# A change to a kernel

A Trainium2 kernel in raw Bass. Each change is traced through the code before it is run; then its result is given, and at the end why.

## The inputs

The reference program's inputs, by name, type and shape:

~~~text
L0_attn_hidden_states: float32 [4, 512, 256]
L0_attn_Wq: float32 [256, 2048]
L0_attn_Wk: float32 [256, 512]
L0_attn_Wv: float32 [256, 512]
L0_attn_Wo: float32 [2048, 256]
L0_ffn_gate_w: float32 [8, 256]
L0_ffn_w_gate: float32 [8, 256, 176]
L0_ffn_w_up: float32 [8, 256, 176]
L0_ffn_w_down: float32 [8, 176, 256]
~~~

## The kernel

This version passes the check below. Parts that the changes do not touch are left out, as marked.

~~~python
from contextlib import ExitStack
import concourse.bass as bass
from concourse import mybir
F32 = mybir.dt.float32
F32R = mybir.dt.float32r
I32 = mybir.dt.int32
BF16 = mybir.dt.bfloat16
ALU = mybir.AluOpType
ACT = mybir.ActivationFunctionType
AX_X = mybir.AxisListType.X
P128 = 128
B, N, HID = 4, 512, 256
# ... lines 13 to 24 left out
TILES = B * N // P128
TPB = N // P128
PEEL = 7
ROUTE = NG - 8
SETS = ((0, 3 * TPB), (3 * TPB, TILES))
SLOT_TILES = [((b - a) * P128 * 2 + E * (P128 - 1)) // P128 for a, b in SETS]
NT_A, NT_B = SLOT_TILES
NT = NT_A + NT_B
MOST = [b - a for a, b in SETS]
ROW = HID + 2
BODY = slice(0, HID)
# ... lines 36 to 44 left out
def later(eng, sem, value):
    if isinstance(value, int) and value <= 0:
        return
    eng.wait_ge(sem, value)
def tri(c):
    return c * (c + 1) // 2
def layer_kernel(nc, x_rows, x_cols, wqkv, wo_in, wgu, wdn, gate, rope_cos, rope_sin, cmat, cmask, slot_x, plane, out):
    with ExitStack() as ctx:
        def sb(name, shape, dt):
            return ctx.enter_context(nc.sbuf_tensor(name, shape, dt))
        def pb(name, shape):
            return ctx.enter_context(nc.psum_tensor(name, shape, F32))
        def sem(name):
            return ctx.enter_context(nc.semaphore(name))
# ... lines 59 to 68 left out
        acc = sb("acc", [P128, TILES, ROW], F32)
# ... lines 70 to 72 left out
        cm = sb("cm", [P128, 3 * P128 + 2 + MOST[0] + NT_A + TILES * E + TILES], F32)
# ... lines 74 to 80 left out
        fresh = cm[:, fresh_at:fresh_at + TILES * E]
        marks = cm[:, fresh_at + TILES * E:fresh_at + TILES * (E + 1)]
# ... lines 83 to 86 left out
        neghalf = sb("neghalf", [P128, C], F32)
# ... lines 88 to 112 left out
        eg = sb("eg", [P128, 2, 2 * P128 + 2], F32)
        gc = sb("gc", [P128, P128 + 2], F32)
        gl = sb("gl", [P128, D], F32)
        nabs = sb("nabs", [P128, D], F32)
        eabs = sb("eabs", [P128, D], F32)
        lnp = sb("lnp", [P128, D], F32)
        nmx = sb("nmx", [P128, GQ + 1], F32)
        se = sb("se", [P128, GQ + 1], F32)
        rse = sb("rse", [P128, 2, GQ + 1], F32)
        nm = sb("nm", [P128, GQ], F32)
# ... lines 123 to 131 stand in the diff
        rank = sb("rank", [P128, TILES, E], F32)
        small = sb("small", [P128, TPB], F32)
        rk1 = sb("rk1", [P128, TPB * E * E], F32)
        rk2 = sb("rk2", [P128, TPB * E * E], F32)
        x1T = sb("x1T", [P128, 4 * P128], F32)
        picked = sb("picked", [P128, TILES * E], F32)
        run = sb("run", [P128, TILES * E], F32)
        before = sb("before", [P128, TILES * E], F32)
        place = sb("place", [P128, MOST[0] * E + E], F32)
        slot = sb("slot", [P128, MOST[0] * E], F32)
        onehot = sb("onehot", [P128, 2, MOST[0] * E], F32)
        part = sb("part", [P128, MOST[0] * E], F32)
        nb = sb("nb", [P128, E], F32)
        upto = sb("upto", [P128, E], F32)
        base = sb("base", [P128, E], F32)
        base128 = sb("base128", [P128, E], F32)
        tef = sb("tef", [P128, NT], F32)
        te = sb("te", [P128, NT], I32)
        back = sb("back", [P128, NT], I32)
        backf = sb("backf", [P128, 2], F32)
        slotf = sb("slotf", [P128, 2, TILES], F32)
# ... lines 153 to 159 stand in the diff
        eqkf = eqk[:, :, :].rearrange("p a b -> p (a b)")
        rpf = rp[:, :, :].rearrange("p a b -> p (a b)")
        xg = qkvf[:, 0:4 * ROW].rearrange("p (a n) -> p a n", a=4)
        xT = rqT[:, :].rearrange("p (a n) -> p a n", a=2)
        sg = qd[:, :, 0:F]
        hbuf = rp[:, :, 0:2 * P128]
        hT = am[:, :].rearrange("p (a n) -> p a n", a=2)
        yo = eqkf[:, 0:YO * HID].rearrange("p (a n) -> p a n", a=YO)
        yg = prf.rearrange("p (a r n) -> p a r n", a=4, r=2)
        xTB = qdT[:, :, :].rearrange("p a b -> p (a b)")
# ... lines 170 to 175 left out
        s_w0 = [sem("s_w0a"), sem("s_w0b")]
        s_wor = sem("s_wor")
        s_sphi, s_splo = sem("s_sphi"), sem("s_splo")
        s_job = [sem("s_job0"), sem("s_job1")]
        s_jhi, s_jlo = sem("s_jhi"), sem("s_jlo")
        s_cst, s_xin, s_tab = (sem(n) for n in ("s_cst", "s_xin", "s_tab"))
        s_xr = [sem("s_xr0"), sem("s_xr1")]
        s_xhs, s_xls = sem("s_xhs"), sem("s_xls")
        s_proj, s_cp, s_mx, s_eq, s_na, s_ea, s_ln = (sem(n) for n in ("s_proj", "s_cp", "s_mx", "s_eq", "s_na", "s_ea", "s_ln"))
        s_re, s_gl, s_rt, s_rp = (sem(n) for n in ("s_re", "s_gl", "s_rt", "s_rp"))
        s_g, s_gc, s_eg, s_qd, s_wf = (sem(n) for n in ("s_g", "s_gc", "s_eg", "s_qd", "s_wf"))
        s_trq, s_trd, s_trk, s_rqT, s_rql, s_qdT, s_kT = (sem(n) for n in ("s_trq", "s_trd", "s_trk", "s_rqT", "s_rql", "s_qdT", "s_kT"))
        s_sc, s_nm, s_exp, s_rl, s_pn = (sem(n) for n in ("s_sc", "s_nm", "s_exp", "s_rl", "s_pn"))
        s_at, s_am, s_pt, s_wta, s_wtd = (sem(n) for n in ("s_at", "s_am", "s_pt", "s_wta", "s_wtd"))
        s_v, s_o, s_kv, s_kvr, s_U, s_oT, s_oTl, s_op, s_acc = (sem(n) for n in ("s_v", "s_o", "s_kv", "s_kvr", "s_U", "s_oT", "s_oTl", "s_op", "s_acc"))
        s_bn, s_ve, s_rs = ([None] + [sem(f"{n}{i}") for i in (1, 2)] for n in ("s_bn", "s_ve", "s_rs"))
        s_x1a, s_gate = sem("s_x1a"), sem("s_gate")
        s_ro, s_xt, s_xe, s_lgm, s_lgc, s_lx, s_pe = (sem(n) for n in ("s_ro", "s_xt", "s_xe", "s_lgm", "s_lgc", "s_lx", "s_pe"))
        s_pick, s_pf, s_pfc, s_te, s_sl, s_wt = (sem(n) for n in ("s_pick", "s_pf", "s_pfc", "s_te", "s_sl", "s_wt"))
        s_zf, s_guw, s_dnw = (sem(n) for n in ("s_zf", "s_guw", "s_dnw"))
        s_sent = [sem("s_sent0"), sem("s_sent1")]
        s_xg = [sem(f"s_xg{i}") for i in range(4)]
        s_tx, s_xT, s_gu, s_sg, s_h = (sem(n) for n in ("s_tx", "s_xT", "s_gu", "s_sg", "s_h"))
# ... lines 199 to 204 stand in the diff
        wv_hi = w_hi[:, :].rearrange("p (v n) -> p v n", v=KV)
        wv_lo = w_lo[:, :].rearrange("p (v n) -> p v n", v=KV)
        def proj_jobs(v):
            return [(wqkv[:, v, a:a + WJOB], wv_hi[:, v, a:a + WJOB], wv_lo[:, v, a:a + WJOB]) for a in (0, WJOB)]
        wo_jobs = [(wo_in[:, a:b], wo_hi[:, a:b], wo_lo[:, a:b]) for a, b in
                   ((a, min(a + WJOB, H * HID)) for a in range(H * HID // 2, H * HID, WJOB))]
        jobs = proj_jobs(1) + proj_jobs(2) + wo_jobs[0:2] + proj_jobs(3) + wo_jobs[2:]
        n_attn = len(jobs)
        def jobs_of(g, c):
            u = C * g + c
            return () if u == 1 else (0, 1) if u == 0 else (u,) if u < n_attn else ()
        PROJ_NEEDS = {0: 2, 1: 4, 2: 8}
# ... lines 217 to 228 stand in the diff
            return stage[:, j % 2, 0:jobs[j][0].shape[1]]
        GU_IN = {18: (0, 2), 22: (2, 4), 26: (4, 6), 30: (6, 8)}
        DN_IN = {18: (0, 3), 22: (3, 6), 26: (6, 8)}
        def last_kv(e, width):
            return min((width * (e + 1) - 1) // (KT2 * QKV), KV - 1)
        def expert_cols(t, e, a, b):
            return t[:, bass.ds(e, 1), a:b].rearrange("p o n -> p (o n)")
        def slot_rows(t, q):
            if q < NT_A:
                return t[0][q * P128:(q + 1) * P128, :]
# ... lines 239 to 241 left out
        def wq_cols(t, kv, k, a, b):
# ... lines 243 to 245 left out
            return v[:, bass.ds(kv, 1), k, a:b].rearrange("p o n -> p (o n)")
# ... lines 247 to 255 left out
        def acc_tile(g, c):
            t = tile_of(g, c)
            if isinstance(t, int):
                return acc[:, t, BODY]
            return acc[:, bass.ds(t, 1), BODY].rearrange("p o n -> p (o n)")
# ... lines 261 to 264 left out
        def _(sp):
            def load_x(g, c):
                t = x_tile(g, c)
                later(sp, s_xls, t - 1)
                sp.dma_start(xraw[:, c % 2, :, :], x_cols.rearrange("(k p) t -> p k t", p=P128)[:, :, t * P128:(t + 1) * P128]) \
                    .then_inc(s_xr[c % 2], 16)
            def load_job(j):
                later(sp, s_jlo, j - 1)
                sp.dma_start(job_stage(j), jobs[j][0]).then_inc(s_job[j % 2], 16)
            load_x(0, 0)
            for i in range(KT2):
                sp.dma_start(prf[:, i * QKV:(i + 1) * QKV], wqkv[:, 0, i * QKV:(i + 1) * QKV]).then_inc(s_w0[i], 16)
            load_x(0, 1)
            sp.dma_start(cos[:, :, :], rope_cos).then_inc(s_cst, 16)
            sp.dma_start(sin[:, :, :], rope_sin).then_inc(s_cst, 16)
            sp.dma_start(cm[:, :], cmat).then_inc(s_cst, 16)
            sp.dma_start(maskb[:, :, :], cmask).then_inc(s_cst, 16)
            sp.dma_start(wTf, wo_in[:, 0:2048]).then_inc(s_wor, 16)
            sp.wait_ge(s_proj, 1)
# ... lines 284 to 287 left out
            sp.dma_start(acc[:, :, BODY], x_rows.rearrange("(t p) n -> p t n", p=P128)).then_inc(s_xin, 16)
            for j in range(2, n_attn):
                load_job(j)
            sp.dma_start(gate_w[:, :], gate).then_inc(s_gate, 16)
            for c in range(C):
                load_x(KV - 1, c + 4)
            def load_experts(k):
                for e in range(*GU_IN.get(k, (0, 0))):
                    sp.wait_ge(s_proj, C * (NG - KV + last_kv(e, GUW) + 1))
                    sp.dma_start(gu_w[:, e, :], wgu[:, e, :]).then_inc(s_guw, 16)
                for e in range(*DN_IN.get(k, (0, 0))):
                    sp.wait_ge(s_proj, C * (NG - KV + last_kv(e, DNW) + 1))
                    sp.dma_start(dn_w[:, e, :], wdn[:, e, :]).then_inc(s_dnw, 16)
            def clear_slots(s, a, b):
                sp.dma_start(slot_x[s].rearrange("(n p) d -> p n d", p=P128)[:, a:b, :],
                             zero[:, :].rearrange("p (o n) -> p o n", o=1).to_broadcast([P128, b - a, ROW])).then_inc(s_zf, 16)
            def load_slots(q):
                if q == 0:
                    sp.wait_ge(s_sent[0], 16 * 2 * MOST[0])
                    sp.wait_ge(s_v, NU - 2)
                    sp.wait_ge(s_rp, NU - 2)
                    sp.wait_ge(s_gl, NU - 2)
                if q == NT_A:
                    sp.wait_ge(s_sent[1], 16 * 2 * MOST[1])
                later(sp, s_tx, q - 3)
                later(sp, s_back, q - 3)
                sp.dma_start(xg[:, q % 4, :], slot_rows(slot_x, q)).then_inc(s_xg[q % 4], 16)
            def load_rows(t):
                if t == 0 or t == SETS[1][0]:
                    for i in range(YO):
                        sp.wait_ge(s_y[i], stored(NT_A if t == 0 else NT, i))
                later(sp, s_cb, t - 3)
                sp.dma_start(yg[:, t % 4, :, :], plane.rearrange("(r m) n -> m r n", r=2)[t * P128:(t + 1) * P128]).then_inc(s_yg[t % 4], 16)
            sp.wait_ge(s_tab, 2)
            clears = [(0, 0, NT_A // 3), (0, NT_A // 3, 2 * NT_A // 3), (0, 2 * NT_A // 3, NT_A), (1, 0, NT_B)]
            for g in range(PEEL, NG):
                for c in range(C):
                    k = C * (g - ROUTE) + c
                    if renews(g):
                        load_x(g, c + 4)
                    if 0 <= k < 4:
                        clear_slots(*clears[k])
                    load_experts(k)
            for q in range(3):
# ... lines 332 to 349 stand in the diff
                u = C * g + c
                cc = c % C
                kv = kv_of(g, c)
                pe.wait_ge(s_xls, x_tile(g, c) + 1)
                later(pe, s_cp, u)
                later(pe, s_rqT, u - 1)
                if c > 2:
                    pe.wait_ge(s_rql, 3 * g + c - 2)
                later(pe, s_qdT, u - 1)
                steps = [(k, x, w) for k in range(KT2) for x, w in ((xs_hi, w_hi), (xs_hi, w_lo), (xs_lo, w_hi))]
                for i, (k, x, w) in enumerate(steps):
                    if between and i == at:
# ... lines 362 to 430 left out
            def output(g, c):
# ... lines 432 to 435 left out
                for i, (h, o, w) in enumerate(steps):
                    a = (kv * GQ + h) * HID
                    r = w[:, a:a + HID] if isinstance(a, int) else w[:, bass.ds(a, HID)]
# ... lines 439 to 466 left out
            def turn_tokens(a, b, to):
                pe.wait_ge(s_x1a, b)
                for i in range(b - a):
                    for k in range(KT2):
                        last = pe.transpose(to[:, (KT2 * i + k) * 128:(KT2 * i + k + 1) * 128],
                                            acc[:, a + i, k * 128:(k + 1) * 128], ident)
# ... lines 473 to 479 left out
            def prefix(s, to):
                a, b = SETS[s][0] * E, SETS[s][1] * E
# ... lines 482 to 487 left out
            def step(g, c, first=False, last=False, k=None):
# ... lines 489 to 494 left out
                if n2:
                    if c == 2 and isinstance(g, int) and g < HEAD:
                        pe.wait_ge(s_jlo, PROJ_NEEDS.get(g, n_attn))
                    if c == 0:
                        project(g, c + 2, lambda: gla_matrix(g, c), at=2)
                    elif c == 1:
                        project(g, c + 2, lambda: gate_sums(g, c + 1), at=4)
# ... lines 502 to 591 left out
            for q in range(1, NT + 2):
                if q + 1 < NT:
                    turn_x(q + 1)
                if q < NT:
# ... lines 596 to 598 left out
                if q - 1 < NT:
# ... lines 600 to 613 left out
        def _(act):
# ... lines 615 to 622 left out
            def exps(g, c):
                u = C * g + c
                n = P128 * (c + 1)
                for h in range(GQ):
                    if h % 2 == 0:
                        act.wait_ge(s_nm, 2 * u + 1 + h // 2)
                    nc.scalar.activation(S[:, h, 0:n], S[:, h, 0:n], ACT.Exp, bias=nm[:, h:h + 1], scale=1.0,
                                         accum_out=ls[:, h:h + 1]).then_inc(s_exp, 1)
            def carry_state(g, c):
# ... lines 632 to 635 left out
                nc.scalar.activation(U[:, :], Ut[:, :], ACT.Copy, scale=eg[:, c % 2, 128:129]).then_inc(s_U, 1)
                if c < C - 1:
                    act.wait_ge(s_U, 3 * g + c)
                    nc.scalar.activation(Us[:, :], U[:, :], ACT.Copy, scale=eg[:, c % 2, 129:130]).then_inc(s_us, 1)
            def exp_gates(g, c):
# ... lines 641 to 644 left out
                nc.scalar.activation(eg[:, par, 0:w], gc[:, 0:w], ACT.Exp, scale=1.0 / GATE_NORM).then_inc(s_eg, 1)
                nc.scalar.activation(eg[:, par, 130:258], gc[:, 0:128], ACT.Exp, scale=-1.0 / GATE_NORM).then_inc(s_eg, 1)
# ... lines 647 to 651 left out
            def features(g, c):
# ... lines 653 to 657 left out
                for h in range(GQ + 1):
                    last = nc.scalar.activation(eqk[:, par, h * 128:(h + 1) * 128], qkv[:, c % C, h * 128:(h + 1) * 128],
                                                ACT.Exp, bias=nmx[:, h:h + 1], scale=1.0, accum_out=se[:, h:h + 1])
                last.then_inc(s_eq, 1)
            def gate_logs(g, c):
# ... lines 663 to 666 left out
                nc.scalar.activation(eabs[:, :], nabs[:, :], ACT.Exp, scale=-1.0).then_inc(s_ea, 1)
                act.wait_ge(s_ea, u + 1)
                later(act, s_gl, u)
                nc.scalar.activation(lnp[:, :], eabs[:, :], ACT.Ln, bias=1.0).then_inc(s_ln, 1)
# ... lines 671 to 726 left out
            def x_out(q):
                act.wait_ge(s_tx, q + 1)
                nc.scalar.copy(xT[:, q % 2, :], PR[:, (q % 2) * 512:(q % 2) * 512 + 256]).then_inc(s_xT, 1)
            def silu(q):
                act.wait_ge(s_gu, q + 1)
                nc.scalar.activation(sg[:, q % 2, :], S[:, q % 2, 0:F], ACT.Silu).then_inc(s_sg, 1)
            def h_out(q):
                act.wait_ge(s_th, q + 1)
                nc.scalar.copy(hT[:, q % 2, :], S[:, 2 + q % 2, 0:256]).then_inc(s_hT, 1)
            def y_out(q):
# ... lines 737 to 746 stand in the diff
            act.preload_act_table_set("natural_log_exp_and_others")
            for i in range(KT2):
                act.wait_ge(s_w0[i], 16)
                nc.scalar.copy(w_hi[:, i * QKV:(i + 1) * QKV], prf[:, i * QKV:(i + 1) * QKV]).then_inc(s_sphi, 1)
            copy_out(0, 0)
            gate_logs(0, 0)
            features(0, 0)
            copy_out(0, 1)
            exp_gates(0, 0)
            features(0, 1)
# ... lines 757 to 776 left out
            for q in range(1, NT + 2):
                if q >= 2:
                    h_out(q - 2)
                if q + 1 < NT:
                    x_out(q + 1)
                if q < NT:
                    silu(q)
                if q >= 2:
                    y_out(q - 2)
                if q == 6:
                    tokens_out(12, xTB[:, 0:512], MS[:, :])
                if q == 7:
# ... lines 789 to 800 stand in the diff
                return t.rearrange("p (h d) -> p h d", d=128)
            def o_low(g, c):
                dve.wait_ge(s_oT, C * g + c + 1)
                nc.vector.tensor_tensor(oT_lo[:, :], OA[:, :], oT_hi[:, :].bitcast(F32), ALU.subtract).then_inc(s_oTl, 1)
            def score_max(g, c, pair):
                u = C * g + c
                n = P128 * (c + 1)
                dve.wait_ge(s_sc, 2 * u + 1 + pair)
                later(dve, s_exp, 4 * u)
                nc.vector.tensor_reduce(nm[:, 2 * pair:2 * pair + 2], S[:, 2 * pair:2 * pair + 2, 0:n], AX_X, ALU.max,
                                        negate=True).then_inc(s_nm, 1)
            def mask_gla(g, c):
                u = C * g + c
                dve.wait_ge(s_at, u + 1)
                nc.vector.tensor_tensor(exp_view(am[:, :]), exp_view(OA[:, :]),
                                        keep.rearrange("p (o t) -> p o t", o=1).to_broadcast([P128, GQ, P128]),
                                        ALU.mult).then_inc(s_am, 1)
            def update_state(g, c):
# ... lines 819 to 823 left out
                if c == 1:
                    nc.vector.tensor_scalar(Ut[:, :], MS[:, 384:512], into, None, ALU.mult).then_inc(s_kvr, 1)
                else:
                    dve.wait_ge(s_us, 2 * g + c - 1)
                    nc.vector.scalar_tensor_tensor(out=Ut[:, :], in0=MS[:, 384:512], scalar=into, in1=Us[:, :],
                                                   op0=ALU.mult, op1=ALU.add).then_inc(s_kvr, 1)
            def normalise(g, c, pair):
# ... lines 831 to 836 left out
                h = slice(2 * pair, 2 * pair + 2)
                nc.vector.tensor_tensor(pr[:, h, 0:n], S[:, h, 0:n], rl[:, h].rearrange("p (h o) -> p h o", o=1)
                                        .to_broadcast([P128, 2, n]), ALU.mult).then_inc(s_pn, 1)
# ... lines 840 to 845 left out
            def decay(g, c):
# ... lines 847 to 853 left out
                for h in range(GQ + 1):
                    e = eg[:, par, 0:128] if h < GQ else eg[:, par, 130:258]
                    done = nc.vector.scalar_tensor_tensor(out=qd[:, par, h * 128:(h + 1) * 128],
                                                          in0=eqk[:, par, h * 128:(h + 1) * 128],
                                                          scalar=rse[:, par, h:h + 1], in1=e, op0=ALU.mult, op1=ALU.mult)
                    if h >= GQ - 1:
                        done.then_inc(s_qd, 1)
            def add_output(g, c):
# ... lines 862 to 864 left out
                nc.vector.scalar_tensor_tensor(out=a, in0=MS[:, 0:HID], scalar=0.5, in1=a, op0=ALU.mult,
# ... lines 866 to 878 left out
            def wo_low(i):
                dve.wait_ge(s_sphi, i + 3)
                a = slice(i * 1024, (i + 1) * 1024)
                nc.vector.tensor_tensor(wo_lo[:, a], wTf[:, a], wo_hi[:, a].bitcast(F32), ALU.subtract).then_inc(s_splo, 1)
            def k_out(g, c):
# ... lines 884 to 887 left out
                a = slice((c % C) * 128, (c % C + 1) * 128)
# ... lines 889 to 893 left out
                nc.vector.tensor_tensor(KT_lo[:, a], MS[:, 0:128], KT_hi[:, a].bitcast(F32), ALU.subtract).then_inc(s_kT, 1)
            def q_low(g, c):
                u = C * g + c
                if c % C:
                    dve.wait_ge(s_rqT, u + 1)
                    nc.vector.tensor_tensor(rq_lo[:, :], PR[:, 0:512], rq_hi[:, :].bitcast(F32), ALU.subtract).then_inc(s_rql, 1)
# ... lines 900 to 905 left out
            def gate_out(g, c):
# ... lines 907 to 909 left out
                nc.vector.scalar_tensor_tensor(out=gl[:, :], in0=qkv[:, c % C, 512:640], scalar=0.0, in1=lnp[:, :],
                                               op0=ALU.min, op1=ALU.subtract).then_inc(s_gl, 1)
# ... lines 912 to 916 left out
            def norm_stats(which, t):
                nc.vector.bn_stats(st[which][:, t % TPB, :], acc[:, t, BODY]).then_inc(s_bn[which], 1)
            def moments(t):
                norm_stats(1, t)
                later(dve, s_x1a, t - TPB + 1)
                dve.wait_ge(s_bn[1], 2 * t + 1)
                nc.vector.bn_aggr(mv[1][:, t % TPB, :], st[1][:, t % TPB, :]).then_inc(s_bn[1], 1)
                dve.wait_ge(s_bn[1], 2 * t + 2)
                nc.vector.tensor_scalar(ve[1][:, t % TPB:t % TPB + 1], mv[1][:, t % TPB, 1:2], EPS, None, ALU.add).then_inc(s_ve[1], 1)
# ... lines 926 to 928 left out
            def of_set(t, s):
                a, b = SETS[s][0] * E, SETS[s][1] * E
# ... lines 931 to 935 left out
            def compare(n, count):
# ... lines 937 to 940 left out
                nc.vector.tensor_tensor(lx[:, :, :], l, small[:, :].rearrange("p (a o) -> p a o", o=1)
                                        .to_broadcast([P128, TPB, E]), ALU.subtract).then_inc(s_lx, 1)
# ... lines 943 to 948 left out
            def route_rank(n):
                r1, r2 = router_of(n)
                link(nc.vector.tensor_tensor(r2, r2, tri8[:, :, :].rearrange("p (o e) f -> p o e f", o=1)
                                             .to_broadcast([P128, TPB, E, E]), ALU.mult))
# ... lines 953 to 956 left out
                t0 = TPB * n - SETS[s][0]
                link(nc.vector.tensor_scalar(of_set(picked, s)[:, t0:t0 + TPB, :], ranks, 2.0, None, ALU.is_lt))
            def count_before(s):
                a, b = SETS[s][0] * E, SETS[s][1] * E
                link(nc.vector.tensor_tensor_scan(run[:, a:b], fresh[:, a:b], picked[:, a:b], 0.0, ALU.mult, ALU.add))
                nc.vector.tensor_tensor(before[:, a:b], run[:, a:b], picked[:, a:b], ALU.subtract).then_inc(s_pick, 1)
# ... lines 963 to 966 left out
            def slot_bases(s):
                m = MOST[s]
                dve.wait_ge(s_pfc, s + 1)
                total = place[:, m * E:m * E + E]
                cmp = rk1[:, 0:E * m].rearrange("p (e j) -> p e j", e=E)
                link(nc.vector.tensor_tensor(cmp, total.rearrange("p (e o) -> p e o", o=1).to_broadcast([P128, E, m]),
                                             cm[:, steps_at:steps_at + m].rearrange("p (o j) -> p o j", o=1)
                                             .to_broadcast([P128, E, m]), ALU.is_gt))
                link(nc.vector.tensor_reduce(nb[:, :], cmp, AX_X, ALU.add))
# ... lines 976 to 983 stand in the diff
                at = rk2[:, 0:nt * E].rearrange("p (i e) -> p i e", e=E)
                link(nc.vector.tensor_tensor(at, cm[:, tile_at:tile_at + nt].rearrange("p (i o) -> p i o", o=1)
                                             .to_broadcast([P128, nt, E]),
                                             base[:, :].rearrange("p (o e) -> p o e", o=1).to_broadcast([P128, nt, E]), ALU.is_ge))
                link(nc.vector.tensor_reduce(tef[:, tile0:tile0 + nt], at, AX_X, ALU.add))
                nc.vector.tensor_scalar(te[:, tile0:tile0 + nt], tef[:, tile0:tile0 + nt], -1.0, None, ALU.add).then_inc(s_te, 1)
            def slots(s, r):
                a, b = SETS[s]
                m = MOST[s]
# ... lines 993 to 1000 left out
                if r == 0:
                    link(nc.vector.tensor_tensor(prod, one, cm[:, tile_at + 1:tile_at + 1 + E].rearrange("p (o e) -> p o e", o=1)
                                                 .to_broadcast([P128, m, E]), ALU.mult))
                    link(nc.vector.tensor_reduce(acc[:, a:b, ROW - 1], prod, AX_X, ALU.add))
                link(nc.vector.tensor_tensor(prod, one, slot[:, 0:w].rearrange("p (e t) -> p t e", e=E), ALU.mult))
                link(nc.vector.tensor_reduce(slotf[:, r, a:b], prod, AX_X, ALU.add))
                if r == 1:
                    nc.vector.tensor_copy(sloti[:, :, a:b], slotf[:, :, a:b]).then_inc(s_sl, 1)
            def route_weigh(s):
                a, b = SETS[s]
# ... lines 1011 to 1014 left out
                for r in range(2):
                    one = onehot[:, r, 0:w].rearrange("p (t e) -> p t e", e=E)
                    prod = part[:, 0:w].rearrange("p (t e) -> p t e", e=E)
                    link(nc.vector.tensor_tensor(prod, one, pe_[:, a:b, :], ALU.mult))
                    link(nc.vector.tensor_reduce(wts[:, r, a:b], prod, AX_X, ALU.add))
                    link(nc.vector.tensor_tensor(wts[:, r, a:b], wts[:, r, a:b], psum_[:, a:b], ALU.mult))
            def step(g, c, first=False, last=False, k=None):
# ... lines 1022 to 1042 left out
                if k is not None:
                    beside("mid", k)
# ... lines 1045 to 1067 left out
                if k is not None:
                    beside("late", k)
# ... lines 1070 to 1074 left out
            def beside(at, k):
                if at == "mid" and k in STATS_AT:
                    moments(STATS_AT[k])
                if (at, k) in COMPARE_AT:
                    compare(COMPARE_AT[at, k], TPB * (COMPARE_AT[at, k] + 1))
                if (at, k) in RANK_AT:
                    route_rank(RANK_AT[at, k])
                if (at, k) == COUNT_AT:
                    count_before(0)
                if (at, k) == BASES_AT:
# ... lines 1085 to 1090 stand in the diff
            def way_back(q):
                dve.wait_ge(s_xg[q % 4], 16 * (q // 4 + 1))
                if q == 0 or q == NT_A:
                    dve.wait_ge(s_te, 1 if q == 0 else 2)
                second = backf[:, q % 2:q % 2 + 1]
                nc.vector.tensor_scalar(second, xg[:, q % 4, ROW - 1:ROW], tef[:, q:q + 1], float(B * N),
                                        ALU.not_equal, ALU.mult).then_inc(s_bf, 1)
                dve.wait_ge(s_bf, q + 1)
                nc.vector.scalar_tensor_tensor(out=back[:, q:q + 1], in0=xg[:, q % 4, HID:HID + 1], scalar=NOWHERE, in1=second,
                                               op0=ALU.add, op1=ALU.add).then_inc(s_back, 1)
            def combine(t):
                a = acc[:, t, BODY]
                dve.wait_ge(s_yg[t % 4], 16 * (t // 4 + 1))
                nc.vector.scalar_tensor_tensor(out=a, in0=yg[:, t % 4, 0, :], scalar=wts[:, 0, t:t + 1], in1=a, op0=ALU.mult,
                                               op1=ALU.add).then_inc(s_c0, 1)
                dve.wait_ge(s_c0, t + 1)
                nc.vector.scalar_tensor_tensor(out=a, in0=yg[:, t % 4, 1, :], scalar=wts[:, 1, t:t + 1], in1=a, op0=ALU.mult,
                                               op1=ALU.add).then_inc(s_cb, 1)
# ... lines 1109 to 1123 stand in the diff
            nc.vector.memset(zero[:, :], 0.0).then_inc(s_tab, 1)
            nc.vector.memset(neghalf[:, :], -0.5)
            for e in range(E):
                if e:
                    nc.vector.memset(tri8[:, e, 0:e], 1.0)
                nc.vector.memset(tri8[:, e, e:E], 0.0)
            nc.vector.memset(ones[:, :], 1.0).then_inc(s_tab, 1)
            for i in range(KT2):
                dve.wait_ge(s_sphi, i + 1)
                a = slice(i * QKV, (i + 1) * QKV)
                nc.vector.tensor_tensor(w_lo[:, a], prf[:, a], w_hi[:, a].bitcast(F32), ALU.subtract).then_inc(s_splo, 1)
# ... lines 1135 to 1148 left out
                for c in range(C):
                    step(g, c)
            dve.wait_ge(s_tab, 2)
            for g in range(PEEL, NG):
                for c in range(C):
                    step(g, c, last=g == NG - 1, k=route_step(g, c))
            o_low(NG - 1, C - 1)
            dve.wait_ge(s_trk, NU)
            nc.vector.memset(hbuf[:, :, F:2 * P128], 0.0).then_inc(s_pad, 1)
            multiply(0)
# ... lines 1159 to 1165 stand in the diff
                    way_back(q)
                if 1 <= q <= TPB:
                    moments(3 * TPB - 1 + q)
                if q == 5:
                    route_weigh(0)
                if q == 8:
                    logits_in(3 * TPB, TILES, MS[:, 0:TPB * E], 13)
                if q == 9:
                    compare(3, 13)
                if q == 10:
# ... lines 1176 to 1182 left out
                if q == 14:
                    tile_experts(1)
                if q in (15, 16):
                    slots(1, q - 15)
                if q == 17:
                    route_weigh(1)
                if q in later_tiles:
                    t = later_tiles[q]
                    combine(t)
                    if t % 2:
# ... lines 1193 to 1200 stand in the diff
                    shift2(3, 0)
                combine(t)
# ... lines 1203 to 1208 stand in the diff
                u = C * g + c
                x4 = qkv[:, c % C, 0:QK].rearrange("p (h w d) -> p h w d", w=2, d=64)
                pool.wait_ge(s_cp, u + 1)
                later(pool, s_rp, u)
                later(pool, s_trk, u - 1)
                for t, src, to in ((cos, x4, rp[:, c % 2, :]), (sin, x4[:, :, ::-1, :], rt[:, :])):
                    tab = t[:, c % C, :].rearrange("p (o w d) -> p o w d", o=1, w=2).to_broadcast([P128, GQ + 1, 2, 64])
                    nc.gpsimd.tensor_tensor(to.rearrange("p (h w d) -> p h w d", w=2, d=64), src, tab,
                                            ALU.mult).then_inc(s_rt, 1)
                pool.wait_ge(s_rt, 2 * (u + 1))
                nc.gpsimd.tensor_tensor(rp[:, c % 2, :], rp[:, c % 2, :], rt[:, :], ALU.add).then_inc(s_rp, 1)
            def weigh_features(g, c):
# ... lines 1221 to 1224 left out
                nc.gpsimd.tensor_tensor(e, e, rse[:, par, :].rearrange("p (h o) -> p h o", o=1)
                                        .to_broadcast([P128, GQ + 1, 128]), ALU.mult).then_inc(s_wf, 1)
            def decay(g, c):
# ... lines 1228 to 1234 left out
                nc.gpsimd.tensor_tensor(qd[:, par, 0:512].rearrange("p (h d) -> p h d", d=128),
                                        eqk[:, par, 0:512].rearrange("p (h d) -> p h d", d=128),
                                        eg[:, par, 0:128].rearrange("p (o d) -> p o d", o=1).to_broadcast([P128, GQ, 128]),
                                        ALU.mult).then_inc(s_qd, 1)
                nc.gpsimd.tensor_tensor(qd[:, par, 512:640], eqk[:, par, 512:640], eg[:, par, 130:258],
                                        ALU.mult).then_inc(s_qd, 1)
# ... lines 1241 to 1246 left out
            def x_split(g, c):
                u = C * g + c
                hi, lo, raw = xs_hi[:, c % C, :, :], xs_lo[:, c % C, :, :], xraw[:, c % 2, :, :]
                nc.gpsimd.tensor_scalar(hi, raw, 1.0, 0.0, ALU.mult, ALU.add).then_inc(s_xhs, 1)
                pool.wait_ge(s_xhs, x_tile(g, c) + 1)
                nc.gpsimd.tensor_tensor(lo, raw, hi.bitcast(F32), ALU.subtract).then_inc(s_xls, 1)
            def split(j):
                hi, lo = jobs[j][1:]
                pool.wait_ge(s_jhi, j + 1)
                nc.gpsimd.tensor_tensor(lo, job_stage(j), hi.bitcast(F32), ALU.subtract).then_inc(s_jlo, 1)
            def step(g, c, first=False, last=False, k=None):
# ... lines 1258 to 1263 left out
                    decay(g, c + 1)
                if not (last and c >= 2):
                    rotate(g, c + 2)
                if renews(g):
                    x_wait(g, c + 4)
                    x_split(g, c + 4)
                if isinstance(g, int):
                    for j in jobs_of(g, c):
                        split(j)
                if k in STATS_AT:
# ... lines 1274 to 1280 stand in the diff
                nc.gpsimd.tensor_tensor(rstd[1][:, i], ve[1][:, i], neghalf[:, i], ALU.pow).then_inc(s_rs[1], 1)
# ... lines 1282 to 1306 stand in the diff
            pool.wait_ge(s_cst, 64)
            rotate(0, 0)
            pool.wait_ge(s_qd, 2)
            x_wait(0, 2)
            x_split(0, 2)
            rotate(0, 1)
            x_wait(0, 3)
            x_split(0, 3)
            pool.wait_ge(s_tab, 2)
            for c in range(C):
                step(0, c, first=True)
            for g in range(1, HEAD):
                for c in range(C):
                    step(g, c)
            nc.gpsimd.tensor_copy(acc[:, :, HID], marks).then_inc(s_mark, 1)
            with pool.Fori(HEAD, PEEL) as g:
                for c in range(C):
                    step(g, c)
            for g in range(PEEL, NG):
# ... lines 1326 to 1339 stand in the diff
            rs2(3, 0)
            rs2(3, 1)
def kernel(L0_attn_hidden_states, L0_attn_Wq, L0_attn_Wk, L0_attn_Wv, L0_attn_Wo, L0_ffn_gate_w, L0_ffn_w_gate,
           L0_ffn_w_up, L0_ffn_w_down):
    import numpy as np
    import concourse.bacc as bacc
    from concourse.bass_utils import run_bass_kernel_spmd
    x = np.ascontiguousarray(L0_attn_hidden_states).reshape(B * N, HID)
    def by_kv(w, heads):
        return w.reshape(KT2, P128, KV, heads * D).transpose(1, 2, 0, 3)
    wqkv = np.concatenate([by_kv(np.asarray(L0_attn_Wq), GQ), by_kv(np.asarray(L0_attn_Wk), 1),
                           by_kv(np.asarray(L0_attn_Wv), 1)], axis=3)
# ... lines 1352 to 1354 left out
    wgu = np.concatenate([per_expert(L0_ffn_w_gate), per_expert(L0_ffn_w_up)], axis=3).transpose(2, 0, 1, 3)
# ... lines 1356 to 1365 left out
    cos2 = np.concatenate([cos, cos], axis=2).astype(f32)
    sin2 = np.concatenate([-sin, sin], axis=2).astype(f32)
# ... lines 1368 to 1370 left out
    token = np.arange(TILES)[None, :] * P128 + s - NOWHERE
    cmat = np.concatenate([s == t, s <= t, (s <= t).astype(f32) - (s < 64), s < 64, s >= 64]
                          + [np.broadcast_to(row, (P128, row.size)) for row in
                             (np.arange(MOST[0]) * P128, np.arange(NT_A), starts)] + [token], axis=1).astype(f32)
    bf16 = mybir.dt.np(BF16)
    cmask = np.stack([(s == t).astype(f32), np.where(t > s, f32(NEG), f32(0.0))], axis=1).astype(bf16)
# ... lines 1377 to 1385 left out
    slot_x = [nc.dram_tensor(f"slot_x{i}", (n * P128, ROW), F32).ap() for i, n in enumerate(SLOT_TILES)]
    plane = nc.dram_tensor("plane", (2 * B * N, HID), F32).ap()
    layer_kernel(nc, slot_x=slot_x, plane=plane, out=out, **aps)
    r = run_bass_kernel_spmd(nc, [arrays], core_ids=[0])
    return r.results[0]["out_0"]
~~~

## The check

Each version is built for the chip and then run in the instruction-level simulator with its race detector on. The run must end, and the outputs must be finite and agree with the reference within bounds. A version can fail by a data race, a semaphore race, a deadlock, NaN or inf, wrong values, a read of memory that it has not written, or a refusal by the build. The simulator fills memory that was never written with NaN and refuses most reads of bytes that still belong to an earlier tile. The race detector takes semaphore waits and drains, with what follows from them, as order. Queue order serves between TensorE's matmuls and transposes, except in the row-tile case below; on another engine it does not order a compute instruction's write after an earlier compute instruction's read, whatever the distance. It also counts as data races, when nothing orders them, two engines on one PSUM bank and 32-partition quadrant, reads included; two matmuls from different row tiles of one tiling mode into one bank and quadrant; and two Pool instructions in which different Q7 cores both read or both write the same 16 partitions, the cores being counted from each operand's start partition. A wait on an engine's compute instruction covers its earlier compute instructions. Most reads of SBUF or PSUM bytes last written under another tensor's name are refused, padding included.

## Change 1, to the kernel above

~~~diff
--- before.py
+++ after.py
@@ -123,9 +123,9 @@
         ls = sb("ls", [P128, GQ], F32)
         rl = sb("rl", [P128, GQ], F32)
         st = [None] + [sb(f"st{i}", [P128, 4, 6], F32) for i in (1, 2)]
-        mv = [None] + [sb(f"mv{i}", [P128, 4, 2], F32) for i in (1, 2)]
-        ve = [None] + [sb(f"ve{i}", [P128, 4], F32) for i in (1, 2)]
-        rstd = [None] + [sb(f"rstd{i}", [P128, 4], F32) for i in (1, 2)]
+        mv = [None] + [sb(f"mv{i}", [P128, (0, 4, TILES)[i], 2], F32) for i in (1, 2)]
+        ve = [None] + [sb(f"ve{i}", [P128, (0, 4, TILES)[i]], F32) for i in (1, 2)]
+        rstd = [None] + [sb(f"rstd{i}", [P128, (0, 4, TILES)[i]], F32) for i in (1, 2)]
         lg = sb("lg", [P128, TILES, E], F32)
         lx = sb("lx", [P128, TPB, E], F32)
         pe_ = sb("pe_", [P128, TILES, E], F32)
@@ -153,7 +153,7 @@
         sloti = sb("sloti", [P128, 2, TILES], I32)
         psum_ = sb("psum_", [P128, TILES], F32)
         wts = sb("wts", [P128, 2, TILES], F32)
-        nmr = sb("nmr", [P128, TPB], F32)
+        nmr = sb("nmr", [P128, TILES], F32)
         prf = pr[:, :, :].rearrange("p a b -> p (a b)")
         wTf = wT[:, :, :].rearrange("p a b -> p (a b)")
         qkvf = qkv[:, :, :].rearrange("p a b -> p (a b)")
@@ -199,6 +199,7 @@
         s_th, s_hT, s_dn, s_yo, s_pad = (sem(n) for n in ("s_th", "s_hT", "s_dn", "s_yo", "s_pad"))
         s_y = [sem(f"s_y{i}") for i in range(YO)]
         s_mark, s_back, s_bf = sem("s_mark"), sem("s_back"), sem("s_bf")
+        s_last = sem("s_last")
         s_yg = [sem(f"s_yg{i}") for i in range(4)]
         s_us = sem("s_us")
         s_c0, s_cb, s_nmr, s_xo, s_out = (sem(n) for n in ("s_c0", "s_cb", "s_nmr", "s_xo", "s_out"))
@@ -217,12 +218,12 @@
         STATS_AT = {1: 0, 2: 1, 3: 2, 5: 3, 6: 4, 7: 5, 9: 6, 10: 7, 14: 8, 15: 9, 17: 10, 18: 11}
         TURN_AT = {k + 1: t for k, t in STATS_AT.items()}
         LOGITS_AT = {k + 2: t for k, t in STATS_AT.items()}
-        COMPARE_AT = {("late", 9): 0, ("late", 13): 1, ("mid", 21): 2}
+        COMPARE_AT = {("late", 9): 0, ("late", 13): 1, ("late", 20): 2}
         RANK_AT = {("late", 10): 0, ("late", 14): 1, ("late", 21): 2}
         EXP_AT = {10: 0, 14: 1, 22: 2}
         COUNT_AT, PREFIX_AT, BASES_AT = ("mid", 22), 23, ("late", 23)
-        SLOTS_AT = {("mid", 24): 0, ("mid", 25): 1}
-        SEND_AT = {25: (0, 2), 26: (2, 4), 27: (4, 6), 28: (6, 8), 29: (8, 10), 30: (10, 12)}
+        SLOTS_AT, EXPERTS_AT = {("late", 23): 0, ("late", 24): 1}, ("late", 26)
+        SEND_AT = {25: (0, 2), 26: (2, 4), 27: (4, 7), 29: (7, 9), 30: (9, 12)}
         def route_step(g, c):
             return C * (g - ROUTE) + c if g >= ROUTE else None
         def job_stage(j):
@@ -332,18 +333,22 @@
                 load_slots(q)
             for q in range(3, NT):
                 load_slots(q)
-                if q >= 38:
-                    load_rows(q - 38)
-            for t in range(NT - 38, TILES):
+                if q >= 37:
+                    load_rows(q - 37)
+            ov = out.rearrange("b (t p) n -> p (b t) n", p=P128)
+            def store(a, b):
+                sp.dma_start(ov[:, a:b, :], acc[:, a:b, BODY]).then_inc(s_out, 16)
+            for t in range(NT - 37, TILES):
+                if t == 3 * TPB:
+                    sp.wait_ge(s_xo, TPB)
+                    store(0, TPB)
                 load_rows(t)
-            ov = out.rearrange("b (t p) n -> p (b t) n", p=P128)
-            for n in range(3):
-                sp.wait_ge(s_xo, TPB * (n + 1))
-                sp.dma_start(ov[:, TPB * n:TPB * (n + 1), :], acc[:, TPB * n:TPB * (n + 1), BODY]).then_inc(s_out, 16)
-            for t in range(3 * TPB, TILES, 2):
-                sp.wait_ge(s_xo, t + 2)
-                sp.dma_start(ov[:, t:t + 2, :], acc[:, t:t + 2, BODY]).then_inc(s_out, 16)
-            sp.wait_ge(s_out, 16 * 5)
+            for a, b in ((TPB, 2 * TPB), (2 * TPB, 3 * TPB), (3 * TPB, 3 * TPB + 2), (3 * TPB + 2, TILES - 1)):
+                sp.wait_ge(s_xo, b)
+                store(a, b)
+            sp.wait_ge(s_last, 1)
+            store(TILES - 1, TILES)
+            sp.wait_ge(s_out, 16 * 6)
         @block.tensor
         def _(pe):
             def project(g, c, between=None, at=3):
@@ -737,10 +742,10 @@
                 act.wait_ge(s_dn, q + 1)
                 later(act, s_y[q % YO], 16 * (q // YO))
                 nc.scalar.copy(yo[:, q % YO, :], OA[:, 0:HID]).then_inc(s_yo, 1)
-            def norm2(n, i):
-                a = acc[:, TPB * n + i, BODY]
-                act.wait_ge(s_nmr, 2 * n + i // 2 + 1)
-                nc.scalar.activation(a, a, ACT.Identity, bias=nmr[:, i:i + 1], scale=rstd[2][:, i:i + 1]).then_inc(s_xo, 1)
+            def norm2(t):
+                a = acc[:, t, BODY]
+                act.wait_ge(s_nmr, t // 2 + 1)
+                nc.scalar.activation(a, a, ACT.Identity, bias=nmr[:, t:t + 1], scale=rstd[2][:, t:t + 1]).then_inc(s_xo, 1)
             def wo_high(i):
                 a = slice(i * 1024, (i + 1) * 1024)
                 nc.scalar.copy(wo_hi[:, a], wTf[:, a]).then_inc(s_sphi, 1)
@@ -789,12 +794,10 @@
                     tokens_out(13, xTB[:, 512:1024], MS[:, :])
                 if q == 11:
                     router_exp(3)
-                if q in (42, 43):
-                    for i in ((0, 1) if q % 4 == 2 else (2, 3)):
-                        norm2(0, i)
-            for n in (1, 2, 3):
-                for i in range(TPB):
-                    norm2(n, i)
+                if q >= 40:
+                    norm2(q - 40)
+            for t in range(NT + 2 - 40, TILES - 1):
+                norm2(t)
         @block.vector
         def _(dve):
             def exp_view(t):
@@ -976,8 +979,6 @@
                 link(nc.vector.tensor_tensor_scan(upto[:, :], ones[:, 0:E], nb[:, :], 0.0, ALU.mult, ALU.add))
                 link(nc.vector.tensor_tensor(base[:, :], upto[:, :], nb[:, :], ALU.subtract))
                 link(nc.vector.tensor_scalar(base128[:, :], base[:, :], float(P128), -1.0, ALU.mult, ALU.add))
-                if s == 0:
-                    tile_experts(s)
             def tile_experts(s):
                 nt = SLOT_TILES[s]
                 tile0 = 0 if s == 0 else NT_A
@@ -1085,6 +1086,8 @@
                     slot_bases(0)
                 if (at, k) in SLOTS_AT:
                     slots(0, SLOTS_AT[at, k])
+                if (at, k) == EXPERTS_AT:
+                    tile_experts(0)
             def multiply(q):
                 dve.wait_ge(s_sg, q + 1)
                 nc.vector.tensor_tensor(hbuf[:, q % 2, 0:F], sg[:, q % 2, :], S[:, q % 2, F:2 * F], ALU.mult).then_inc(s_h, 1)
@@ -1109,15 +1112,14 @@
                 dve.wait_ge(s_cb, t + 1)
                 norm_stats(2, t)
             def moments2(n, h):
-                i = slice(2 * h, 2 * h + 2)
+                i = slice(TPB * n + 2 * h, TPB * n + 2 * h + 2)
                 dve.wait_ge(s_bn[2], 2 * TPB * n + 4 * h + 2)
-                later(dve, s_xo, TPB * n - 2 + 2 * h)
                 for j in (2 * h, 2 * h + 1):
-                    nc.vector.bn_aggr(mv[2][:, j, :], st[2][:, j, :]).then_inc(s_bn[2], 1)
+                    nc.vector.bn_aggr(mv[2][:, TPB * n + j, :], st[2][:, j, :]).then_inc(s_bn[2], 1)
                 dve.wait_ge(s_bn[2], 2 * TPB * n + 4 * h + 4)
                 nc.vector.tensor_scalar(ve[2][:, i], mv[2][:, i, 1], EPS, None, ALU.add).then_inc(s_ve[2], 1)
             def shift2(n, h):
-                i = slice(2 * h, 2 * h + 2)
+                i = slice(TPB * n + 2 * h, TPB * n + 2 * h + 2)
                 dve.wait_ge(s_rs[2], 2 * n + h + 1)
                 nc.vector.scalar_tensor_tensor(out=nmr[:, i], in0=mv[2][:, i, 0], scalar=-1.0, in1=rstd[2][:, i],
                                                op0=ALU.mult, op1=ALU.mult).then_inc(s_nmr, 1)
@@ -1159,7 +1161,7 @@
             way_back(0)
             add_output(NG - 1, C - 1)
             dve.wait_ge(s_acc, NU)
-            later_tiles = {37 + t: t for t in range(3 * TPB)}
+            later_tiles = {36 + t: t for t in range(3 * TPB)}
             for q in range(1, NT + 2):
                 if q < NT:
                     multiply(q)
@@ -1193,8 +1195,6 @@
                         moments2(t // TPB, (t % TPB) // 2)
                     elif t:
                         shift2((t - 2) // TPB, ((t - 2) % TPB) // 2)
-            combine(3 * TPB - 1)
-            moments2(2, 1)
             shift2(2, 1)
             for t in range(3 * TPB, TILES):
                 if t == TILES - 1:
@@ -1203,6 +1203,8 @@
                 if t % 2:
                     moments2(3, (t % TPB) // 2)
             shift2(3, 1)
+            a = acc[:, TILES - 1, BODY]
+            nc.vector.tensor_scalar(a, a, mv[2][:, TILES - 1, 0:1], rstd[2][:, TILES - 1:TILES], ALU.subtract, ALU.mult).then_inc(s_last, 1)
         @block.gpsimd
         def _(pool):
             def rotate(g, c):
@@ -1274,7 +1276,8 @@
                     norm1(STATS_AT[k])
                 if k in SEND_AT:
                     for t in range(*SEND_AT[k]):
-                        send(t)
+                        for r in range(2):
+                            send(t, r)
             def norm1(t):
                 i = slice(t % TPB, t % TPB + 1)
                 pool.wait_ge(s_ve[1], t + 1)
@@ -1282,25 +1285,24 @@
                 pool.wait_ge(s_rs[1], t + 1)
                 nc.gpsimd.tensor_scalar(acc[:, t, BODY], acc[:, t, BODY], mv[1][:, t % TPB, 0:1], rstd[1][:, i],
                                         ALU.subtract, ALU.mult).then_inc(s_x1a, 1)
-            def send(t):
+            def send(t, r):
                 s = 0 if t < SETS[0][1] else 1
-                if t == SETS[s][0]:
+                if t == SETS[s][0] and r == 0:
                     pool.wait_ge(s_sl, s + 1)
                     pool.wait_ge(s_zf, 64)
                     pool.wait_ge(s_mark, 1)
                     pool.wait_ge(s_x1a, SETS[s][1])
-                for r in range(2):
-                    nc.gpsimd.indirect_dma_start(slot_x[s], bass.IndirectOffsetOnAxis(ap=sloti[:, r, t:t + 1], axis=0),
-                                                 acc[:, t, :], None).then_inc(s_sent[s], 16)
+                nc.gpsimd.indirect_dma_start(slot_x[s], bass.IndirectOffsetOnAxis(ap=sloti[:, r, t:t + 1], axis=0),
+                                             acc[:, t, :], None).then_inc(s_sent[s], 16)
             def send_back(q):
                 pool.wait_ge(s_yo, q + 1)
                 pool.wait_ge(s_back, q + 1)
                 nc.gpsimd.indirect_dma_start(plane, bass.IndirectOffsetOnAxis(ap=back[:, q:q + 1], axis=0),
                                              yo[:, q % YO, :], None, bounds_check=2 * B * N - 1, oob_is_err=False).then_inc(s_y[q % YO], 16)
             def rs2(n, h):
-                i = slice(2 * h, 2 * h + 2)
+                i = slice(TPB * n + 2 * h, TPB * n + 2 * h + 2)
                 pool.wait_ge(s_ve[2], 2 * n + h + 1)
-                nc.gpsimd.tensor_tensor(rstd[2][:, i], ve[2][:, i], neghalf[:, i], ALU.pow).then_inc(s_rs[2], 1)
+                nc.gpsimd.tensor_tensor(rstd[2][:, i], ve[2][:, i], neghalf[:, 0:2], ALU.pow).then_inc(s_rs[2], 1)
             for c in range(2):
                 x_wait(0, c)
                 x_split(0, c)
@@ -1326,14 +1328,14 @@
                 for c in range(C):
                     step(g, c, last=g == NG - 1, k=route_step(g, c))
             norms = {0: (12, 14), 1: (14, 15), 2: (15, 16)}
-            sends = {14: 12, 15: 13, 16: 14, 17: 15}
-            deviations = {36 + 2 * i: (i // 2, i % 2) for i in range(5)}
+            sends = {15 + i: (3 * TPB + i // 2, i % 2) for i in range(2 * TPB)}
+            deviations = {35 + 2 * i: (i // 2, i % 2) for i in range(5)}
             for q in range(NT):
                 for t in range(*norms.get(q, (0, 0))):
                     norm1(t)
                 send_back(q)
                 if q in sends:
-                    send(sends[q])
+                    send(*sends[q])
                 if q in deviations:
                     rs2(*deviations[q])
             rs2(2, 1)
~~~

### Trace

1. The hunks in order.
   - mv[2], ve[2], rstd[2] and nmr grow from 4 to TILES columns; index-1 copies stay at 4.
   - s_last is new.
   - COMPARE_AT moves set 2 to late 20. SLOTS_AT moves to late 23 and 24. EXPERTS_AT is late 26. SEND_AT is regrouped.
   - SP: load_rows starts one trip earlier; output becomes six stores, tiles 0–3 early and tile 15 alone on s_last.
   - ACT: norm2 takes t, runs from q = 40, and stops at tile 14.
   - DVE: tile_experts(0) leaves slot_bases; moments2 loses its s_xo wait; later_tiles shifts by one; tile 15 is normalised at the end.
   - Pool: send takes r; sends moves to q = 15..22; deviations moves to 35; rs2 uses `neghalf[:, 0:2]`.

2. Numbers. TILES = 16, TPB = 4, E = 8, MOST = 12 and 4. SLOT_TILES are (3072+1016)//128 = 31 and (1024+1016)//128 = 15, so NT = 46. The DVE and ACT loops run q = 1..47, the Pool loop 0..45.

3. Sizes. The growth is 96 + 48 + 48 + 48 = 240 bytes per partition before padding, which is small. `(0, 4, TILES)[i]` with i = 1, 2 gives 4 and 16. moments and norm1 still index `t % TPB` in the 4-wide copies. neghalf is C wide, and C = 4 by the four `c` steps, so 0:2 fits and matches the two columns of rstd[2][:, i]. Its memset precedes `memset(ones)`, whose s_tab increment Pool has waited for.

4. Routing: does slots(0, 0) at late 23 find base128? beside tests BASES_AT first, then SLOTS_AT, so slot_bases(0) runs first in the same call, and its last op, base128, goes through link. Does it need tef or te? The printed lines of slots use onehot, slot, part and the constants at `tile_at + 1`; lines 993 to 1000 are left out. On the printed lines, te is not an input.

5. tile_experts(0) at late 26 reads base, written at late 23. The next writer of base is slot_bases(1), in the later expert loop. rk2 is scratch there: route_rank(2) is at late 21, compare(3) not before q = 9. The write of `at` and its reduction are linked; the last op increments s_te. way_back(0) waits s_te ≥ 1 after the attention steps, whose last k is 31, so it is met. PE readers of te lie in left-out lines.

6. compare(2, 12) at late 20: LOGITS_AT puts tile 11 at step 18 + 2 = 20, so it is now in the step of its own logits. Is the logits copy before "late" on DVE? Lines 1045 to 1067 and 1070 to 1074 are left out, as are the waits in compare, so this cannot be settled from print. RANK_AT stays late 21 and EXP_AT 22, both after it.

7. Sends. SEND_AT covers 0–1, 2–3, 4–6, 7–8, 9–11: twelve tiles, two DMAs each, s_sent[0] = 24·16 = 384, what load_slots(0) waits for. The first waits s_sl ≥ 1, incremented at late 24, before Pool's step 25 needs it. For set 1, i = 0..7 gives (12,0), (12,1) … (15,1): eight DMAs, 128, matching `16 * 2 * MOST[1]`. The guarded (12, 0) comes first, at q = 15. There Pool waits s_sl ≥ 2 from DVE q = 16, which needs silu(16). ACT reaches that after y_out(13), whose send_back predecessors Pool has issued, so there is no cycle. load_slots(31) needs Pool's q = 22 only.

8. load_rows and combine. The SP loop gives t = 0..8 at q = 37..45, then 9..15. DVE combines t at q = 36 + t, t = 0..11, all within q ≤ 47, which covers the removed combine(11) and moments2(2,1). combine(0) at DVE q = 36 needs load_rows(0), behind load_slots(37), which wants s_tx and s_back ≥ 34; way_back(36) has already run. The s_y waits are on set-A stores, up to send_back(30), from y_out(30) at ACT q = 32. For t = 8, load_slots(45) wants s_back ≥ 42 while DVE is at 44. Closed.

9. Cycle among DVE, Pool and ACT.
   - moments2(0,0) is at DVE q = 37; rs2(0,0) at Pool q = 35; shift2(0,0) at DVE q = 38. Pool needs y_out(35), at ACT q = 37.
   - shift2(0,1) at DVE q = 40 needs rs2(0,1) at Pool 37, hence y_out(37) at ACT 39. ACT 39 does not wait for DVE 40.
   - norm2(0) at ACT 40 wants s_nmr ≥ 1 (DVE 38); norm2(2) at 42 wants 2 (DVE 40); norm2(4) at 44 wants 3 (DVE 42); norm2(6) at 46 wants 4 (DVE 44). Each target needs silu no later than ACT q − 2.
   - The last in-loop shift is t = 10 at q = 46, needing rs2(2,0) at Pool 43, after y_out(43) at ACT 45. ACT reaches 46's silu first, since norm2(5) at 45 needs only s_nmr 3.

10. Tail. After the loop DVE does shift2(2,1) with s_rs ≥ 6, given by Pool's rs2(2,1). t = 13 runs moments2(3,0), t = 15 runs shift2(3,0) first, then moments2(3,1) and shift2(3,1). s_nmr ends at 8. ACT continues with t = 8..14; norm2(14) wants 8. load_rows(12) follows `sp.wait_ge(s_xo, TPB)`, met by norm2(3) at ACT q = 43, which needs no load_rows beyond t = 11.

11. The removed s_xo wait guarded reuse of four-wide mv, ve, rstd and nmr. Every tile now has its own column. st[2] remains four wide: bn_stats of tile t + 4 overwrites what bn_aggr of t read, and moments2 waits for those aggregations with `2 * TPB * n + 4 * h + 4`, so the write is ordered after the read.

12. The final DVE tensor_scalar writes acc tile 15 in place. The Trainium skill's Vector page warns that the DRAIN does not make a same-engine read-after-write safe, so waits are needed. combine(15)'s write: its tail waits `s_cb, t + 1`. The bn_stats read of that tile: moments2(3,1) waits s_bn ≥ 24 + 4 + 2 = 30, seven pairs at 4 plus two stats. mv column 15: wait at 32. rstd column 15: shift2(3,1) waits s_rs ≥ 8. Scalars are both fp32 [P, 1], legal as pointer scalars. The value is (x − mean)·rstd, the same as Identity with bias −mean·rstd.

13. Stores. (0,4) after s_xo ≥ 4; then 8, 12, 14, 15; tile 15 after s_last ≥ 1. ACT gives exactly 15 increments. Six stores give 96, the final wait. Ranges tile 0..16 without overlap. Each s_out use is waited only at its total, so shared increments mislead no wait.

14. Weighing. The riskiest new access is the in-place write of acc tile 15 by DVE; it closes through s_cb 16, s_bn 30 and 32, and s_rs 8. The schedule shifts close by number. What remains is the early compare and slots, whose deciding waits are not printed. The forecast is a pass.

Verdict before the run: it passes the check (chance of passing: 82 in 100).

### Result

The version passed the check. It also gave the right result on a Trainium2 chip.

## Why change 1 passed

A near version deadlocked:

~~~text
DeadlockException: Deadlock detected!
simulate(): machine quiescent with 15 timeline(s) still parked — deadlock:
  Core 0: PL waits for ACT, ACT waits for PE, PE waits for SP, SP waits for PL.
  The program has branches, so an instruction said to be still to come may never run.
  Core 0: PL is stuck at I-15622 (EventSemaphore, just before kernel.py:1303): s_yo (Sem196) is 28 and must be >= 29. ACT I-10887 (TensorCopy, kernel.py:745) would add 1, but comes 3 instructions after I-10882, where ACT is stuck; 17 more instructions would add to it.
  Core 0: ACT is stuck at I-
~~~

From that version to this one:

~~~diff
--- before.py
+++ after.py
@@ -334,10 +334,10 @@
             for q in range(3, NT):
                 load_slots(q)
-                if q >= 38:
-                    load_rows(q - 38)
+                if q >= 37:
+                    load_rows(q - 37)
             ov = out.rearrange("b (t p) n -> p (b t) n", p=P128)
             def store(a, b):
                 sp.dma_start(ov[:, a:b, :], acc[:, a:b, BODY]).then_inc(s_out, 16)
-            for t in range(NT - 38, TILES):
+            for t in range(NT - 37, TILES):
                 if t == 3 * TPB:
                     sp.wait_ge(s_xo, TPB)
@@ -350,5 +350,4 @@
             store(TILES - 1, TILES)
             sp.wait_ge(s_out, 16 * 6)
-            sp.wait_ge(s_out, 16 * 5)
         @block.tensor
         def _(pe):
@@ -796,7 +795,7 @@
                 if q == 11:
                     router_exp(3)
-                if q >= 42:
-                    norm2(q - 42)
-            for t in range(NT + 2 - 42, TILES - 1):
+                if q >= 40:
+                    norm2(q - 40)
+            for t in range(NT + 2 - 40, TILES - 1):
                 norm2(t)
         @block.vector
@@ -1163,5 +1162,5 @@
             add_output(NG - 1, C - 1)
             dve.wait_ge(s_acc, NU)
-            later_tiles = {37 + t: t for t in range(3 * TPB)}
+            later_tiles = {36 + t: t for t in range(3 * TPB)}
             for q in range(1, NT + 2):
                 if q < NT:
@@ -1197,6 +1196,4 @@
                     elif t:
                         shift2((t - 2) // TPB, ((t - 2) % TPB) // 2)
-            combine(3 * TPB - 1)
-            moments2(2, 1)
             shift2(2, 1)
             for t in range(3 * TPB, TILES):
@@ -1332,6 +1329,6 @@
                     step(g, c, last=g == NG - 1, k=route_step(g, c))
             norms = {0: (12, 14), 1: (14, 15), 2: (15, 16)}
-            sends = {18 + i + i // 2: (3 * TPB + i // 2, i % 2) for i in range(2 * TPB)}
-            deviations = {37 + 2 * i: (i // 2, i % 2) for i in range(5)}
+            sends = {15 + i: (3 * TPB + i // 2, i % 2) for i in range(2 * TPB)}
+            deviations = {35 + 2 * i: (i // 2, i % 2) for i in range(5)}
             for q in range(NT):
                 for t in range(*norms.get(q, (0, 0))):
~~~

The change could most easily have broken at Pool's set-1 sends. `load_slots(31)`, with q equal to `NT_A`, waits `s_sent[1]` for `16 * 2 * MOST[1]`, which is 128, so all eight sends must have landed. `x_out(31)` depends on that load and stands at ACT q = 30, before `y_out(28)`. Pool's `send_back(q)` precedes the send of the same trip and waits `s_yo` ≥ q + 1. The last send must therefore stand at q ≤ 27.

The passing line `sends = {15 + i: ...}` puts it at q = 22. `send_back(22)` needs `y_out(22)`, at ACT q = 24, well before `x_out(31)`.

The near version's `18 + i + i // 2` gives 18, 19, 21, 22, 24, 25, 27, 28. At q = 28 Pool waits `s_yo` ≥ 29 before the eighth send, which is the message's "s_yo (Sem196) is 28 and must be >= 29". SP then waits for Pool, PE for SP's load, ACT for PE, and `y_out(28)` never runs. That is the printed cycle. The message is cut before ACT's own wait, so `x_out(31)` as its stopping place is likely. The deciding rule, in-order queues with these counts, comes from the code and the message. The passing version also gave the right result on the chip.

The trace in hindsight. Step 7 decided it, with 128 and the last send at q = 22, but it checked a cycle only for the first send, through `s_sl`. It did not follow the last send through `send_back(22)` and `y_out(22)` to `x_out(31)`, the path that deadlocked nearby. Its "needs Pool's q = 22 only" is false: `load_slots(31)` also waits `s_tx` and `s_back` at 28. Step 9's "46's silu" is false: `if q < NT` with NT = 46 makes `silu(45)` the last. The recounted totals elsewhere agree with the code. Steps 4, 5 and 6 leaned on left-out lines, and step 3 inferred C; the pass settles step 6's doubt about the early compare for the simulator.

To carry over. When sends that a later load waits for are spread over more loop trips, find the last send's trip and check that everything ahead of it on its queue can finish without that load.
